# Rescheduling the first-pass weight rounding, the second half of the activation-quantise transposes, and the first-pass gate waits

A Trainium2 kernel in raw Bass, reviewed for correctness before it was run.

## The reference

~~~python
import numpy as np
import jax
import jax.numpy as jnp
def _softmax(x, axis=-1):
    return jax.nn.softmax(x, axis=axis)
def _gelu(x):
    return jax.nn.gelu(x, approximate=True)
def _silu(x):
    return jax.nn.silu(x)
def _sigmoid(x):
    return jax.nn.sigmoid(x)
def _layernorm(x, axis=-1, eps=1e-05):
    m = jnp.mean(x, axis=axis, keepdims=True)
    v = jnp.var(x, axis=axis, keepdims=True)
    return (x - m) / jnp.sqrt(v + eps)
def _scatter_add(tgt, idx, src, axis=0):
    return tgt.at[idx].add(src)
def _segment_sum(src, seg, n):
    return jax.ops.segment_sum(src, seg, n)
kernel_name = 'mk_flamingo_gated_d2_seqx_r4_019133'
def setup_inputs(seed: int=0):
    np.random.seed(seed)
    _w = jnp.asarray
    def _rec_inputs():
        import jax
        import jax.numpy as jnp
        _rk = jax.random.key(seed)
        x = 2.818e-05 + 1 * jax.random.normal(jax.random.fold_in(_rk, 1), (4, 512, 512), jnp.float32)
        _lenS = 512 - jax.random.randint(jax.random.fold_in(_rk, 7), (4,), 0, max(1, 512 // 4) + 1, jnp.int32)
        _lenS2 = 512 - jax.random.randint(jax.random.fold_in(_rk, 8), (4,), 0, max(1, 512 // 4) + 1, jnp.int32)
        _ctx_1024P = jax.random.normal(jax.random.fold_in(_rk, 11), (4, 16, 256), jnp.float32)
        _ctx_1024c = jax.random.dirichlet(jax.random.fold_in(_rk, 511), 0.3 * jnp.ones((16,), jnp.float32), (4, 512))
        _ctx_1024t = jnp.einsum('bsk,bkd->bsd', _ctx_1024c, _ctx_1024P)
        _ctx_1024t = _ctx_1024t * jax.lax.rsqrt(jnp.mean(jnp.square(_ctx_1024t)) + 1e-12) * 0.953939
        ctx_1024 = 7.22013e-05 + 1.00017 * (_ctx_1024t + 0.3 * jax.random.normal(jax.random.fold_in(_rk, 611), (4, 512, 256), jnp.float32))
        _g = jax.random.normal(jax.random.fold_in(_rk, 9001), (2, 2), jnp.float32)
        _g = jnp.sign(_g) * jnp.maximum(jnp.abs(_g), 1.0) + (_g == 0) * 1.0
        g_xattn = _g[0]
        g_ffn = _g[1]
        return (x, ctx_1024, g_xattn, g_ffn)
    x, ctx_1024, g_xattn, g_ffn = _rec_inputs()
    def _L0_xattn_setup():
        import jax, jax.numpy as jnp
        import numpy as np
        B_, L_, D_MODEL = (4, 512, 256)
        D_STATE, D_CONV, EXPAND = (16, 4, 2)
        D_INNER = EXPAND * D_MODEL
        DT_RANK = (D_MODEL + 15) // 16
        def silu(x):
            return x * jax.nn.sigmoid(x)
        key = jax.random.key(seed)
        ks = jax.random.split(key, 10)
        f32 = jnp.float32
        hidden_states = jax.random.normal(ks[0], (B_, L_, D_MODEL), dtype=f32)
        z = jax.random.normal(ks[1], (B_, D_INNER, L_), dtype=f32)
        in_proj_w = jax.random.normal(ks[2], (D_INNER, D_MODEL), dtype=f32) * 0.02
        conv_w = jax.random.normal(ks[3], (D_INNER, 1, D_CONV), dtype=f32) * 0.1
        conv_b = jax.random.normal(ks[4], (D_INNER,), dtype=f32) * 0.02
        x_proj_w = jax.random.normal(ks[5], (DT_RANK + 2 * D_STATE, D_INNER), dtype=f32) * 0.02
        dt_proj_w = jax.random.uniform(ks[6], (D_INNER, DT_RANK), dtype=f32, minval=-DT_RANK ** (-0.5), maxval=DT_RANK ** (-0.5))
        dt = jnp.exp(jax.random.uniform(ks[7], (D_INNER,), dtype=f32, minval=np.log(0.001), maxval=np.log(0.1)))
        dt_proj_b = jnp.log(jnp.expm1(dt))
        A_log = jnp.log(jnp.broadcast_to(jnp.arange(1, D_STATE + 1, dtype=f32), (D_INNER, D_STATE)))
        D = jnp.ones((D_INNER,), f32)
        return {'hidden_states': hidden_states, 'z': z, 'in_proj_w': in_proj_w, 'conv_w': conv_w, 'conv_b': conv_b, 'x_proj_w': x_proj_w, 'dt_proj_w': dt_proj_w, 'dt_proj_b': dt_proj_b, 'A_log': A_log, 'D': D}
    _L0_xattn_all = _L0_xattn_setup()
    _L0_xattn_in = {k: v for k, v in _L0_xattn_all.items() if k in ('in_proj_w', 'conv_w', 'conv_b', 'x_proj_w', 'dt_proj_w', 'dt_proj_b', 'A_log', 'D')}
    del _L0_xattn_all
    def _L0_ffn_setup():
        import jax, jax.numpy as jnp
        import numpy as np
        EPS = 1e-05
        def _bitlinear(x, w):
            rms = jax.lax.rsqrt(jnp.maximum(jnp.mean(w * w), EPS))
            w_quant = jnp.clip(jnp.round(w * rms), -1.0, 1.0) / rms
            w_quant = jax.lax.stop_gradient(w_quant - w) + w
            scale = 127.0 / jnp.maximum(jnp.max(jnp.abs(x), axis=-1, keepdims=True), EPS)
            x_quant = jnp.clip(jnp.round(x * scale), -128.0, 127.0) / scale
            x_quant = jax.lax.stop_gradient(x_quant - x) + x
            return jnp.einsum('bsd,fd->bsf', x_quant, w_quant)
        key = jax.random.key(seed)
        k1, k2, k3 = jax.random.split(key, 3)
        n_embd, d_ff = (512, 2048)
        B, S = (4, 512)
        x = jax.random.normal(k1, (B, S, n_embd), dtype=jnp.float32)
        w1 = jax.random.normal(k2, (d_ff, n_embd), dtype=jnp.float32) * 0.02
        w2 = jax.random.normal(k3, (n_embd, d_ff), dtype=jnp.float32) * 0.02
        return {'x': x, 'w1': w1, 'w2': w2}
    _L0_ffn_all = _L0_ffn_setup()
    _L0_ffn_in = {k: v for k, v in _L0_ffn_all.items() if k in ('w1', 'w2')}
    del _L0_ffn_all
    def _L1_xattn_setup():
        import jax, jax.numpy as jnp
        import numpy as np
        key = jax.random.key(seed)
        ks = jax.random.split(key, 6)
        B, L, N, C, D = (8, 128, 512, 256, 128)
        return {'teacher_logits': jax.random.normal(ks[0], (B, L, N), dtype=jnp.float32), 'teacher_features': jax.random.normal(ks[1], (B, N, C), dtype=jnp.float32), 'Wq': jax.random.normal(ks[2], (D, C), dtype=jnp.float32) * (1.0 / np.sqrt(C)), 'bq': jnp.zeros((D,), dtype=jnp.float32), 'Wk': jax.random.normal(ks[3], (D, C), dtype=jnp.float32) * (1.0 / np.sqrt(C)), 'bk': jnp.zeros((D,), dtype=jnp.float32)}
    _L1_xattn_all = _L1_xattn_setup()
    _L1_xattn_in = {k: v for k, v in _L1_xattn_all.items() if k in ('Wq', 'bq', 'Wk', 'bk')}
    del _L1_xattn_all
    def _L1_ffn_setup():
        import jax, jax.numpy as jnp
        import numpy as np
        L, N, E, H, K = (512, 8, 512, 2048, 8)
        key = jax.random.key(seed)
        ks = jax.random.split(key, 6)
        return {'x': jax.random.normal(ks[0], (L, N, E), dtype=jnp.float32), 'proj1': jax.random.normal(ks[1], (H, E), dtype=jnp.float32) * 0.02, 'proj1_bias': jax.random.normal(ks[2], (H,), dtype=jnp.float32) * 0.02, 'proj2': jax.random.normal(ks[3], (E, H), dtype=jnp.float32) * 0.02, 'proj2_bias': jax.random.normal(ks[4], (E,), dtype=jnp.float32) * 0.02, 'gate_w': jax.random.normal(ks[5], (E, K), dtype=jnp.float32)}
    _L1_ffn_all = _L1_ffn_setup()
    _L1_ffn_in = {k: v for k, v in _L1_ffn_all.items() if k in ('proj1', 'proj1_bias', 'proj2', 'proj2_bias', 'gate_w')}
    del _L1_ffn_all
    return {'x': x, 'ctx_1024': ctx_1024, 'g_xattn': g_xattn, 'g_ffn': g_ffn, 'L0_xattn_in_proj_w': _L0_xattn_in['in_proj_w'], 'L0_xattn_conv_w': _L0_xattn_in['conv_w'], 'L0_xattn_conv_b': _L0_xattn_in['conv_b'], 'L0_xattn_x_proj_w': _L0_xattn_in['x_proj_w'], 'L0_xattn_dt_proj_w': _L0_xattn_in['dt_proj_w'], 'L0_xattn_dt_proj_b': _L0_xattn_in['dt_proj_b'], 'L0_xattn_A_log': _L0_xattn_in['A_log'], 'L0_xattn_D': _L0_xattn_in['D'], 'L0_ffn_w1': _L0_ffn_in['w1'], 'L0_ffn_w2': _L0_ffn_in['w2'], 'L1_xattn_Wq': _L1_xattn_in['Wq'], 'L1_xattn_bq': _L1_xattn_in['bq'], 'L1_xattn_Wk': _L1_xattn_in['Wk'], 'L1_xattn_bk': _L1_xattn_in['bk'], 'L1_ffn_proj1': _L1_ffn_in['proj1'], 'L1_ffn_proj1_bias': _L1_ffn_in['proj1_bias'], 'L1_ffn_proj2': _L1_ffn_in['proj2'], 'L1_ffn_proj2_bias': _L1_ffn_in['proj2_bias'], 'L1_ffn_gate_w': _L1_ffn_in['gate_w']}
def reference(x, ctx_1024, g_xattn, g_ffn, L0_xattn_in_proj_w, L0_xattn_conv_w, L0_xattn_conv_b, L0_xattn_x_proj_w, L0_xattn_dt_proj_w, L0_xattn_dt_proj_b, L0_xattn_A_log, L0_xattn_D, L0_ffn_w1, L0_ffn_w2, L1_xattn_Wq, L1_xattn_bq, L1_xattn_Wk, L1_xattn_bk, L1_ffn_proj1, L1_ffn_proj1_bias, L1_ffn_proj2, L1_ffn_proj2_bias, L1_ffn_gate_w):
    import jax
    import jax.numpy as jnp
    def _L0_xattn_ref(hidden_states, z, in_proj_w, conv_w, conv_b, x_proj_w, dt_proj_w, dt_proj_b, A_log, D):
        import jax, jax.numpy as jnp
        import numpy as np
        B_, L_, D_MODEL = (4, 512, 256)
        D_STATE, D_CONV, EXPAND = (16, 4, 2)
        D_INNER = EXPAND * D_MODEL
        DT_RANK = (D_MODEL + 15) // 16
        def silu(x):
            return x * jax.nn.sigmoid(x)
        Bsz, L, _ = hidden_states.shape
        d_inner, _, d_conv = conv_w.shape
        dt_rank = dt_proj_w.shape[1]
        d_state = A_log.shape[1]
        x = jnp.einsum('bld,ed->bel', hidden_states, in_proj_w)
        xc = jax.lax.conv_general_dilated(x, conv_w, window_strides=(1,), padding=[(d_conv - 1, 0)], feature_group_count=d_inner, dimension_numbers=('NCH', 'OIH', 'NCH'))
        x = silu(xc + conv_b[None, :, None])
        x_dbl = jnp.einsum('bdl,ed->bel', x, x_proj_w)
        dt_low, Bm, Cm = jnp.split(x_dbl, [dt_rank, dt_rank + d_state], axis=1)
        dt = jnp.einsum('brl,dr->bdl', dt_low, dt_proj_w)
        dt = jax.nn.softplus(dt + dt_proj_b[None, :, None])
        A = -jnp.exp(A_log)
        dt_t = jnp.moveaxis(dt, -1, 0)
        B_t = jnp.moveaxis(Bm, -1, 0)
        C_t = jnp.moveaxis(Cm, -1, 0)
        u_t = jnp.moveaxis(x, -1, 0)
        def step(state, inp):
            d, b, c, u = inp
            dA = jnp.exp(d[..., None] * A)
            state = state * dA + (d * u)[..., None] * b[:, None, :]
            y = jnp.einsum('bdn,bn->bd', state, c)
            return (state, y)
        state0 = jnp.zeros((Bsz, d_inner, d_state), x.dtype)
        _, ys = jax.lax.scan(step, state0, (dt_t, B_t, C_t, u_t))
        y = jnp.moveaxis(ys, 0, 2)
        y = y + D[None, :, None] * x
        y = y * silu(z)
        return jnp.swapaxes(y, 1, 2)
    def _L0_ffn_ref(x, w1, w2):
        import jax, jax.numpy as jnp
        import numpy as np
        EPS = 1e-05
        def _bitlinear(x, w):
            rms = jax.lax.rsqrt(jnp.maximum(jnp.mean(w * w), EPS))
            w_quant = jnp.clip(jnp.round(w * rms), -1.0, 1.0) / rms
            w_quant = jax.lax.stop_gradient(w_quant - w) + w
            scale = 127.0 / jnp.maximum(jnp.max(jnp.abs(x), axis=-1, keepdims=True), EPS)
            x_quant = jnp.clip(jnp.round(x * scale), -128.0, 127.0) / scale
            x_quant = jax.lax.stop_gradient(x_quant - x) + x
            return jnp.einsum('bsd,fd->bsf', x_quant, w_quant)
        h = _bitlinear(x, w1)
        h = jax.nn.gelu(h, approximate=False)
        out = _bitlinear(h, w2)
        return out
    def _L1_xattn_ref(teacher_logits, teacher_features, Wq, bq, Wk, bk):
        import jax, jax.numpy as jnp
        import numpy as np
        query = jnp.einsum('bnc,dc->bnd', teacher_features, Wq) + bq
        key = jnp.einsum('bnc,dc->bnd', teacher_features, Wk) + bk
        energy = jnp.einsum('bnd,bmd->bnm', query, key)
        attention = jax.nn.softmax(energy, axis=-1)
        x_m = jnp.einsum('bln,bmn->blm', teacher_logits, attention)
        return x_m
    def _L1_ffn_ref(x, proj1, proj1_bias, proj2, proj2_bias, gate_w):
        import jax, jax.numpy as jnp
        import numpy as np
        L, N, E, H, K = (512, 8, 512, 2048, 8)
        dst = jnp.argmax(jnp.einsum('lne,ek->lnk', x, gate_w), axis=-1)
        h = jax.nn.gelu(jnp.einsum('lne,he->lnh', x, proj1) + proj1_bias, approximate=False)
        out = jnp.einsum('lnh,eh->lne', h, proj2) + proj2_bias
        del dst
        return out
    x = x + jnp.tanh(g_xattn[0]) * _L0_xattn_ref(ctx_1024, _layernorm(x, axis=-1), L0_xattn_in_proj_w, L0_xattn_conv_w, L0_xattn_conv_b, L0_xattn_x_proj_w, L0_xattn_dt_proj_w, L0_xattn_dt_proj_b, L0_xattn_A_log, L0_xattn_D)
    x = x + jnp.tanh(g_ffn[0]) * _L0_ffn_ref(_layernorm(x, axis=-1), L0_ffn_w1, L0_ffn_w2)
    x = x + jnp.tanh(g_xattn[1]) * _L1_xattn_ref(_layernorm(x, axis=-1), ctx_1024, L1_xattn_Wq, L1_xattn_bq, L1_xattn_Wk, L1_xattn_bk)
    x = x + jnp.tanh(g_ffn[1]) * _L1_ffn_ref(_layernorm(x, axis=-1), L1_ffn_proj1, L1_ffn_proj1_bias, L1_ffn_proj2, L1_ffn_proj2_bias, L1_ffn_gate_w)
    return x
_drawn_inputs = setup_inputs
def setup_inputs(seed=0):
    import zlib
    import numpy as np
    out = dict(_drawn_inputs(seed))
    spreads = {'g_ffn': (-1.0, 0.6),
     'L0_xattn_D': (1.0, 0.6),
     'L1_xattn_bq': (0.0, 0.1),
     'L1_xattn_bk': (0.0, 0.8)}
    factors = {'L0_xattn_in_proj_w': 3.761,
     'L0_xattn_conv_w': 3.779,
     'L0_xattn_conv_b': 8.0,
     'L0_xattn_x_proj_w': 8.0,
     'L0_xattn_dt_proj_w': 8.0,
     'L0_xattn_dt_proj_b': 8.0,
     'L0_xattn_A_log': 8.0,
     'L1_ffn_proj1_bias': 7.964,
     'L1_ffn_proj2_bias': 4.48}
    for name, (base, spread) in spreads.items():
        noise = np.random.default_rng([zlib.crc32(name.encode()), seed]).standard_normal(out[name].shape)
        drawn = base * np.exp(spread * noise) if base else spread * noise
        out[name] = jnp.asarray(drawn.astype(out[name].dtype))
    for name, factor in factors.items():
        out[name] = (out[name] * factor).astype(out[name].dtype)
    return out
~~~

## The kernel before

This version passed the check below.

Parts that the change does not touch are left out, as marked.

~~~python
from contextlib import ExitStack
import numpy as np
import concourse.bass as bass
from concourse import mybir
F32 = mybir.dt.float32
BF16 = mybir.dt.bfloat16
F32R = mybir.dt.float32r
ALU = mybir.AluOpType
ACT = mybir.ActivationFunctionType
AX = mybir.AxisListType
P = 128
B = 4
L = 512
D = 512
C = 256
FF = 2048
NS = 16
R = 16
TAPS = 4
T = L // P
J = D // P
KC = C // P
FT = FF // P
FC = FF // 512
HALF = 2
W = HALF * L
HN = NS * (J // HALF)
SCANBUFS = 3
DECAYBUFS = 3
RING = 4
PAD = TAPS - 1
LN_EPS = 1e-5
Q_EPS = 1e-5
MAGIC = 1.5 * 2.0 ** 23
SLOTS = 15
PC_CONVW, PC_CONVB, PC_DTB, PC_D, PC_ALOG = 0, TAPS, TAPS + 1, TAPS + 2, TAPS + 3
PC_N = TAPS + 3 + NS
SCAN_SLOTS = {4: (0, None), 5: (1, 2), 6: (3, 4), 7: (5, 6), 8: (7, 8), 9: (9, 10), 10: (11, 12), 11: (13, 14), 12: (15, None)}
QK_SLOT = 5
ATT_SLOTS = {6: 0, 7: 1, 8: 2, 9: 3}
ATT_LAST_SLOT = 10
ZSTAT_SLOT = 10
ZS_SLOT = 12
GATE_SLOT = 13
QUANT_SLOT = 14
W_SQUARE = {3: (0, (0, 1)), 4: (0, (2, 3)), 9: (1, (0, 1)), 10: (1, (2, 3))}
W_MEAN = {5: 0, 11: 1}
W_SCALE = {6: (0, (0, 1)), 7: (0, (2, 3)), 11: (1, (0, 1)), 12: (1, (2, 3))}
W_ROUND = {slot + 1: what for slot, what in W_SCALE.items()}
SUM_BANKS = (4, 5)
DT_BANKS = (0, 1, 5, 6)
FFN_UP = {5: (0, None), **{6 + i: (2 * i + 1, 2 * i + 2) for i in range(FT // 2 - 1)}, 13: (FT - 1, None)}
FFN_DOWN = {6: (0, None), **{7 + i: (2 * i + 1, 2 * i + 2) for i in range(FT // 2 - 1)}, 14: (None, FT - 1)}
def state_at(slot, which):
    return SCAN_SLOTS[slot][which] if slot in SCAN_SLOTS else None
def in_parts(ap):
    return ap.bitcast(F32R)
class Tally:
    def __init__(self, sem, per):
        self.sem, self.per, self.n = sem, per, 0
    def start(self):
        assert self.n in (0, self.per), (self.n, self.per)
        self.n = 0
    def link(self, eng, b, ins):
        self.n += 1
        ins.then_inc(self.sem, 1)
        eng.wait_ge(self.sem, b * self.per + self.n)
def program(nc, x_d, ctxT_d, ipw_d, xpw_d, dtw_d, pch_d, w1_d, w2_d, wqk_d, bqk_d, ffn_d, b1_d, b2_d, gate_d,
            ident_d, identb_d, pick_d, out_d):
    with ExitStack() as ctx:
        def sb(name, shape, dt=F32):
            return ctx.enter_context(nc.sbuf_tensor(name, shape, dt))
        def sb_mixer(name, shape, dt=F32):
            return mixer_only.enter_context(nc.sbuf_tensor(name, shape, dt))
        def sem(name):
            return ctx.enter_context(nc.semaphore(name))
        banks = [ctx.enter_context(nc.psum_tensor(f"bank{i}", [P, 512], F32)) for i in range(8)]
        ident = sb("ident", [P, P])
        identb = sb("identb", [P, P], BF16)
        pick = sb("pick", [P, 2 * NS], BF16)
        ones = sb("ones", [P, P])
        expo = sb("expo", [P, 3])
# ... lines 83 to 85 left out
        pch = sb("pch", [P, J, PC_N])
        a_neg = sb("a_neg", [P, J, NS])
        wqk = sb("wqk", [P, KC, 2, P])
        bqk = sb("bqk", [P, 2])
# ... lines 90 to 256 left out
        def _(sp):
# ... lines 258 to 269 left out
            for c in range(4):
                sp.wait_ge(s_wq, c + 1)
                sp.dma_start(stage[:, c * FF:(c + 1) * FF].rearrange("p (k f) -> p k f", k=FT // 4),
                             w2_d[c * (FF // 4):(c + 1) * (FF // 4)].rearrange("(k p) f -> p k f", p=P))\
# ... lines 274 to 300 left out
        def _(pe):
            def scan_bcast(b, n, i):
# ... lines 303 to 305 left out
                else:
                    pe.wait_ge(s_bcc, b * 2 * NS + 2 * n + i)
                pe.matmul(banks[0][:], pick[:, i * NS + n:i * NS + n + 1].broadcast_to([P, P]), xd3[:],
                          start=True, stop=True).then_inc(s_bc, 1)
# ... lines 310 to 319 left out
            def sum_halves(slot, which):
                n = state_at(slot, which)
                if n:
                    sum_half(n - 1)
                if n == NS - 1:
                    sum_half(n)
            def att_transpose(b, j):
# ... lines 327 to 330 left out
            def project(b, prev, j):
                if j == 0:
                    pe.wait_ge(s_ctx, b * 16 + 16)
                    if prev is not None:
                        pe.wait_ge(s_x1, prev * T + T)
                elif j == 1 and prev is not None:
                    pe.wait_ge(s_qT, prev * T + T)
                elif j >= 2:
                    pe.wait_ge(s_inprojc, b * J + j - 1)
                for k in range(KC):
# ... lines 341 to 348 left out
            def step_sizes(b, prev):
                pe.wait_ge(s_xd, b + 1)
                if prev is not None:
                    pe.wait_ge(s_gelu, prev * T * FC + T * FC)
                for j in range(J):
# ... lines 354 to 361 left out
            def energies(b, j):
                if j:
                    pe.wait_ge(s_att, b * J + j)
                else:
                    pe.wait_ge(s_qk, b * 2 + 2)
                pe.matmul(banks[1][:], qk[:, 0, j * P:(j + 1) * P], qk[:, 1, :],
                          start=True, stop=True).then_inc(s_emm, 1)
            def gate_transposes(b, ts):
                for t in ts:
# ... lines 371 to 377 left out
                    last.then_inc(s_yT, 1)
            def q_transposes(b, ts):
                for t in ts:
                    pe.wait_ge(s_q1, b * T + t + 1)
                    if t:
                        pe.wait_ge(s_qT, b * T + t)
                    else:
                        pe.wait_ge(s_x1, b * T + T - 1)
                    for k in range(J):
                        last = pe.transpose(bf_bank[1][:, k * P:(k + 1) * P], q1[:, t % 2, k * P:(k + 1) * P], identb[:])
                    last.then_inc(s_q1T, 1)
            def up1(b, t, cs=range(FC)):
                pe.wait_ge(s_qT, b * T + t + 1)
                for c in cs:
                    g = t * FC + c
                    if g >= 3:
                        pe.wait_ge(s_gelu, b * T * FC + g - 2)
                    elif g == 0:
                        pe.wait_ge(s_x4, b * T + 1)
                    for k in range(J):
                        last = pe.matmul(banks[4 + g % 3][:], qT[:, k, t * P:(t + 1) * P],
                                         w1q[:, k, c * 512:(c + 1) * 512], start=k == 0, stop=k == J - 1)
                    last.then_inc(s_mm1, 1)
            def down1(b, t):
                pe.wait_ge(s_ev0, b * T + t + 1)
                pe.wait_ge(s_ev1, b * T + t + 1)
                if t:
                    pe.wait_ge(s_x2, b * T + t)
                for f in range(FT):
                    last = pe.matmul(banks[7][:], hqT[:, f, :], w2q[:, f, :], start=f == 0, stop=f == FT - 1)
                last.then_inc(s_mm2, 1)
            def transpose_h(b, t):
                pe.wait_ge(s_hq, b * T + t + 1)
                for r in range(2):
                    if r == 0:
                        if t:
                            pe.wait_ge(s_ev0, b * T + t)
                    elif t >= 2:
                        pe.wait_ge(s_xnTc, b * 2 * T + t - 1)
                    elif t:
                        pe.wait_ge(s_ev1, b * T + t)
                    for i in range(FT // 2):
                        f = r * (FT // 2) + i
                        last = pe.transpose(bf_bank[2 + r][:, i * P:(i + 1) * P], hq[:, f * P:(f + 1) * P],
                                            identb[:])
                    last.then_inc(s_hqT, 1)
            def norm_transpose(b, i):
                bank = 3 if i < T else 2 + i % 2
                pe.wait_ge(s_xn, b * 2 * T + i + 1)
                if i < T:
# ... lines 428 to 448 left out
            def f_up(b, f):
                if f is None:
                    return
                if f >= 2:
                    pe.wait_ge(s_fgelu, b * FT + f - 1)
                else:
                    pe.wait_ge(s_xnTc, b * 2 * T + 2 * T)
                pe.wait_ge(s_ring[f % RING], (b * (FT // RING) + f // RING + 1) * 16)
# ... lines 457 to 460 left out
            def f_down(b, f):
                if f is None:
                    return
                pe.wait_ge(s_fgelu, b * FT + f + 1)
# ... lines 465 to 470 left out
            def product(bank, parts, first, last):
                for i, (weights, moving) in enumerate(parts):
                    out = pe.matmul(bank[:], in_parts(weights), in_parts(moving),
                                    start=first and i == 0, stop=last and i == len(parts) - 1)
                return out
            def tail_up(b, f):
# ... lines 477 to 502 left out
            def middle(b, m, prev, scans, rest):
                if not rest:
                    pe.wait_ge(s_const, const_wait)
                    pe.wait_ge(s_ones, 2)
# ... lines 507 to 523 left out
                if scans:
                    scan_bcast(m, 0, 0)
                if rest:
                    norm_transpose(b, 2)
                    attend(b, 1)
                if scans:
                    scan_bcast(m, 0, 1)
                if rest:
                    norm_transpose(b, 3)
                    attend(b, 2)
            def pass_(b, scans, rest=True):
                m, prev = (b + 1, b) if rest else (0, None)
                for slot in range(SLOTS if scans else 5):
                    ups, downs = FFN_UP.get(slot, (None, None)), FFN_DOWN.get(slot, (None, None))
                    if slot == 3:
                        middle(b, m, prev, scans, rest)
                    if rest and slot == 0:
                        up1(b, 0)
                    if scans and slot == 0:
                        project(m, prev, 0)
                    if rest:
                        if slot < 2:
                            up1(b, slot + 1)
                        if slot == 4:
                            norm_transpose(b, 4)
                            attend(b, 3)
                            norm_transpose(b, 5)
                    if scans:
                        if slot == 0:
                            project(m, prev, 1)
                            project(m, prev, 2)
                        if slot == 1:
                            project(m, prev, 3)
                        bcast_next(m, slot, 0, 0)
                        if slot in ATT_SLOTS and ATT_SLOTS[slot]:
                            att_transpose(m, ATT_SLOTS[slot] - 1)
                        if slot == ATT_LAST_SLOT:
# ... lines 561 to 565 left out
                    if rest:
# ... lines 567 to 572 left out
                        f_up(b, ups[0])
                    else:
                        weights(slot)
                    if scans:
                        bcast_next(m, slot, 0, 1)
# ... lines 578 to 581 left out
                    if rest:
                        if slot == 4:
                            norm_transpose(b, 7)
                        f_up(b, ups[1])
                    else:
                        sum_halves(slot, 0)
                    if scans:
                        bcast_next(m, slot, 1, 0)
                        if slot == GATE_SLOT:
                            gate_transposes(m, (2, 3))
                    if rest:
                        f_down(b, downs[0])
                    if scans:
                        bcast_next(m, slot, 1, 1)
                        if slot == QUANT_SLOT:
                            q_transposes(m, (0, 1))
                    if rest:
                        f_down(b, downs[1])
                    else:
                        sum_halves(slot, 1)
                    if scans and slot == QUANT_SLOT:
                        q_transposes(m, (2, 3))
                if not scans:
                    tail(b)
            def weights(slot):
                if slot in W_MEAN:
                    weight_mean(W_MEAN[slot])
            def weight_mean(i):
                pe.wait_ge(s_wsq, 4 * i + 4)
                for c in range(4):
                    last = pe.matmul(banks[3][:, i:i + 1], ones[:], wsum[:, i, c:c + 1], start=c == 0, stop=c == 3)
                last.then_inc(s_wmean, 1)
            pe.wait_ge(s_first, first_wait)
            pass_(None, True, rest=False)
            pe.wait_ge(s_wq, 8)
            with pe.Fori(0, B - 1) as i:
                pass_(i, True)
            pass_(B - 1, False)
        @block.scalar
        def _(act):
            def copy_bc(b, n, i):
                dst = (bcast, ccast)[i]
                act.wait_ge(s_bc, b * 2 * NS + 2 * n + i + 1)
                if n >= 2:
                    if i:
                        act.wait_ge(s_hc, b * HN + 2 * (n - 1))
                    else:
                        act.wait_ge(s_dbu, b * NS + n - 1)
                        act.wait_ge(s_dbuP, b * NS + n - 1)
                act.activation(dst[:, n % 2, :], banks[0][:], ACT.Copy).then_inc(s_bcc, 1)
            def copy_next(b, slot, which, i):
                n = state_at(slot, which)
                if n is not None and n + 1 < NS:
                    copy_bc(b, n + 1, i)
            def decay_half(b, s):
                if s >= DECAYBUFS:
                    act.wait_ge(s_scan, b * HN + s - DECAYBUFS + 1)
                n, p = divmod(s, 2)
                if n == 0:
# ... lines 641 to 645 left out
            def decays(b, slot, which, part):
                n = state_at(slot, which)
                if n is not None:
                    if n == 0 and part == 0:
                        decay_half(b, 0)
                    if 2 * n + 1 + part < HN:
                        decay_half(b, 2 * n + 1 + part)
            def project_copy(b, prev, j):
                act.wait_ge(s_inproj, b * J + j + 1)
                if j >= 2:
                    act.wait_ge(s_conv, b * J + j - 1)
                elif prev is not None and j == 0:
                    act.wait_ge(s_y, prev * 2 + 2)
                    act.wait_ge(s_yT, prev * T + T)
# ... lines 660 to 665 left out
            def low_rank_copy(b, prev):
                act.wait_ge(s_xdbl, b + 1)
                if prev is not None:
                    act.wait_ge(s_bc, prev * 2 * NS + 2 * NS)
                act.activation(xd[:], banks[0][:], ACT.Copy)
                act.activation(xd3[:], banks[0][:], ACT.Copy).then_inc(s_xd, 1)
            def softplus(b, prev):
                if prev is not None:
                    act.wait_ge(s_acc, prev * HN + HN)
                for j in range(J):
                    act.wait_ge(s_dtmm, b * J + j + 1)
# ... lines 677 to 686 left out
            def first_copy(b, prev, i):
                if i:
                    act.wait_ge(s_split, b + 1)
                elif prev is not None:
                    act.wait_ge(s_dbu, prev * NS + NS)
                    act.wait_ge(s_dbuP, prev * NS + NS)
                copy_bc(b, 0, i)
            def weight_high(b, f):
# ... lines 695 to 698 left out
            def tail(b):
                act.wait_ge(s_scan, B * HN)
                act.wait_ge(s_dbu, B * NS)
                act.wait_ge(s_dbuP, B * NS)
                weight_high(b, 0)
                weight_high(b, 1)
# ... lines 705 to 715 left out
            def middle(b, m, prev, scans, rest):
                if not rest:
                    set_up()
                    weights(3)
                if rest:
                    gelu1(b, 3)
# ... lines 722 to 737 left out
            def att_copy(b, prev, j):
                act.wait_ge(s_eT, b * J + j + 1)
                if prev is not None:
                    act.wait_ge(s_xm, prev * T + T)
                act.activation(attT[:, :, j * P:(j + 1) * P], banks[1][:].rearrange("p (k m) -> p k m", k=J),
# ... lines 743 to 752 left out
            def gates_silu(b):
                act.wait_ge(s_emm, b * J + J)
                for j in range(J):
                    act.wait_ge(s_zrs, b * J + j + 1)
                    act.activation(zs[j // HALF][:, j % HALF, :], xres[:, j, :], ACT.Silu, scale=zst[:, j, 9:10],
                                   bias=zst[:, j, 10:11]).then_inc(s_zs, 1)
            def q_copy(b, ts):
                for t in ts:
                    act.wait_ge(s_q1T, b * T + t + 1)
# ... lines 762 to 764 left out
            def gelu1(b, t):
                for c in range(FC):
                    g = t * FC + c
                    act.wait_ge(s_mm1, b * T * FC + g + 1)
                    if c == 0 and t >= 2:
                        act.wait_ge(s_hq, b * T + t - 1)
                    act.activation(h[t % 2][:, c * 512:(c + 1) * 512], banks[4 + g % 3][:], ACT.Gelu,
                                   scale=mst[:, t, 13:14]).then_inc(s_gelu, 1)
            def norm_copy(b, i, parts=False):
                act.wait_ge(s_xnT, b * 2 * T + i + 1)
                t = i % T
                if i >= T:
                    act.wait_ge(s_xm, b * T + t + 1)
                bank = 3 if i < T else 2 + i % 2
                if parts:
                    act.activation(in_parts(x_high[:, :, t * P:(t + 1) * P]),
# ... lines 781 to 786 left out
                    act.wait_ge(s_mm2, b * T + t)
                act.activation(hqT[:, 0:FT // 2, :], bf_bank[2].rearrange("p (f l) -> p f l", l=P),
                               ACT.Copy).then_inc(s_ev0, 1)
                act.wait_ge(s_hqT, b * 2 * T + 2 * t + 2)
                act.activation(hqT[:, FT // 2:, :], bf_bank[3].rearrange("p (f l) -> p f l", l=P),
                               ACT.Copy).then_inc(s_ev1, 1)
            def f_gelu(b, f):
                act.wait_ge(s_fmm1, b * FT + f + 1)
                if f >= 4:
                    act.wait_ge(s_fmm2, b * FT + f - 3)
                act.activation(hT[:, f % 4, :], banks[2 + f % 2][:], ACT.Gelu, bias=b1[:, f:f + 1]).then_inc(s_fgelu, 1)
            def pass_(b, scans, rest=True):
                m, prev = (b + 1, b) if rest else (0, None)
                for slot in range(SLOTS if scans else 5):
                    if slot == 3:
                        middle(b, m, prev, scans, rest)
                    if rest and slot == 0:
                        gelu1(b, 0)
                    if scans and slot == 0:
                        project_copy(m, prev, 0)
                    if rest and slot == 4:
                        norm_copy(b, 4, not scans)
                    if scans and slot == 4:
                        decays(m, slot, 0, 0)
                        decays(m, slot, 0, 1)
                    if rest:
                        if slot < 2:
                            gelu1(b, slot + 1)
                        if slot == 4:
                            norm_copy(b, 5, not scans)
                    if scans:
                        if slot == 0:
                            project_copy(m, prev, 1)
                            project_copy(m, prev, 2)
                        if slot == 1:
                            project_copy(m, prev, 3)
                        copy_next(m, slot, 0, 0)
                        if slot in ATT_SLOTS and ATT_SLOTS[slot]:
                            att_copy(m, prev, ATT_SLOTS[slot] - 1)
                        if slot == ATT_LAST_SLOT:
# ... lines 827 to 831 left out
                    if rest:
                        if slot < 2:
                            h_copy(b, slot)
                        if slot == 4:
                            norm_copy(b, 6, not scans)
                    elif slot != 3:
                        weights(slot)
                    if scans:
                        if slot == 1:
# ... lines 841 to 844 left out
                        if slot in ATT_SLOTS:
                            energy_exp(m, ATT_SLOTS[slot])
                        if slot == QK_SLOT:
                            qk_copy(m, prev, 1)
                    if rest:
                        if slot == 4:
                            norm_copy(b, 7, not scans)
                        for f in FFN_UP.get(slot, ()):
                            if f is not None:
                                f_gelu(b, f)
                    if scans:
                        copy_next(m, slot, 1, 0)
                        decays(m, slot, 1, 0)
                        copy_next(m, slot, 1, 1)
                        decays(m, slot, 1, 1)
                        if slot == ZS_SLOT:
                            gates_silu(m)
                        if slot == QUANT_SLOT:
                            q_copy(m, range(T))
                    if not rest:
                        weights_last(slot)
                if not scans:
                    tail(b)
            def weights(slot):
                if slot in W_SQUARE:
                    square(*W_SQUARE[slot])
                if slot in W_MEAN:
                    mean(W_MEAN[slot])
            def weights_last(slot):
                if slot in W_ROUND:
                    quantise(*W_ROUND[slot])
                if slot in W_SCALE:
                    scale(*W_SCALE[slot])
            def set_up():
                act.wait_ge(s_const, const_wait)
                act.activation(gates[:], gates[:], ACT.Tanh).then_inc(s_gates, 1)
                act.activation(a_neg[:], pch[:, :, PC_ALOG:], ACT.Exp).then_inc(s_aneg, 1)
# ... lines 882 to 885 left out
            def square(i, cs):
                junk = (w1q if i == 0 else w2q)[:].rearrange("p a b -> p (a b)")
                for c in cs:
                    act.wait_ge(s_stage2[c] if i else s_stage, 16)
                    act.activation(junk[:, c * FF:(c + 1) * FF], stage[:, c * FF:(c + 1) * FF], ACT.Square,
                                   accum_out=wsum[:, i, c:c + 1]).then_inc(s_wsq, 1)
# ... lines 892 to 900 left out
            def quantise(i, cs):
                dst = (w1q if i == 0 else w2q)[:].rearrange("p a b -> p (a b)")
                for c in cs:
                    act.wait_ge(s_wclip, 4 * i + c + 1)
                    act.activation(dst[:, c * FF:(c + 1) * FF], stage[:, c * FF:(c + 1) * FF], ACT.Copy,
                                   bias=-MAGIC).then_inc(s_wq, 1)
            act.wait_ge(s_first, first_wait)
            pass_(None, True, rest=False)
# ... lines 909 to 912 left out
        def _(dve):
            def half_step(b, prev, n, p):
# ... lines 915 to 918 left out
                if p == 0:
                    dve.wait_ge(s_bcc, b * 2 * NS + 2 * n + 1)
                    if s >= SCANBUFS and prev is None:
                        dve.wait_ge(s_sum, (s - SCANBUFS + 1) // 2)
                    elif s >= SCANBUFS:
                        dve.wait_ge(s_acc, b * HN + s - SCANBUFS + 1)
                    dve.tensor_tensor(w3, du[:, js, :], bcast[:, n % 2, :].unsqueeze(1).broadcast_to([P, HALF, L]),
                                      ALU.mult).then_inc(s_dbu, 1)
                    dve.wait_ge(s_dbu, b * NS + n + 1)
                else:
                    dve.wait_ge(s_dbuP, b * NS + n + 1)
                dve.wait_ge(s_decay, b * HN + s + 1)
                dve.tensor_tensor_scan(flat, decay[:, s % DECAYBUFS, :, :].rearrange("p a l -> p (a l)"), flat, 0.0,
                                       ALU.mult, ALU.add).then_inc(s_scan, 1)
                dve.wait_ge(s_scan, b * HN + s + 1)
                dve.wait_ge(s_bcc, b * 2 * NS + 2 * n + 2)
                dve.tensor_tensor(w3, w3, ccast[:, n % 2, :].unsqueeze(1).broadcast_to([P, HALF, L]),
                                  ALU.mult).then_inc(s_hc, 1)
            def convolve(b, j):
# ... lines 938 to 940 left out
                for k in range(TAPS - 1):
                    ins = dve.scalar_tensor_tensor(u[:, j, :], xpad[:, j % 2, k:k + L], pch[:, j, k:k + 1],
                                                   u[:, j, :], ALU.mult, ALU.add)
                    if k < TAPS - 2:
                        dve_p.link(dve, b, ins)
                    else:
                        ins.then_inc(s_conv, 1)
            def split(b):
# ... lines 949 to 971 left out
            def weight_low(f):
                dve.wait_ge(s_whigh, f + 1)
                if f == 0:
                    dve.wait_ge(s_acc, B * HN)
                dve.tensor_tensor(in_parts(w_low[:, f % 3, :]), ring[:, f % RING, :], w_high[:, f % 3, :],
                                  ALU.subtract).then_inc(s_wlow, 1)
# ... lines 978 to 991 left out
            def middle(b, m, scans, rest):
                if not rest:
                    gate_bias()
                if rest:
# ... lines 996 to 1023 left out
            def half(b, prev, slot, which, p):
                if state_at(slot, which) is not None:
                    half_step(b, prev, state_at(slot, which), p)
            def energy_max(b, slot):
                if slot in ATT_SLOTS:
                    j = ATT_SLOTS[slot]
                    dve.wait_ge(s_emm, b * J + j + 1)
                    dve.tensor_reduce(ast[:, j, 0:1], banks[1][:], AX.X, ALU.max, negate=True).then_inc(s_emax, 1)
            def mixer_last(b, prev, slot):
                if slot == ZSTAT_SLOT:
                    dve.wait_ge(s_x, b * 16 + 16)
                    for j in range(J):
                        dve_m.link(dve, b, dve.bn_stats(zst[:, j, 0:6], xres[:, j, :]))
                        carry_wait(dve, "dve")
                        dve.bn_aggr(zst[:, j, 6:8], zst[:, j, 0:6]).then_inc(s_zst, 1)
                if slot in ATT_SLOTS:
                    att_probs(b, slot)
                if slot == GATE_SLOT:
                    for p in range(2):
                        js = slice(p * HALF, (p + 1) * HALF)
                        dve.wait_ge(s_zs, b * J + (p + 1) * HALF)
                        dve.wait_ge(s_acc, HN if prev is None else b * HN + HN - 1 + p)
                        if prev is None and p:
                            for q in range(HALF):
                                dve_w.link(dve, 0, dve.tensor_tensor(u[:, HALF + q, :], u[:, HALF + q, :],
                                                                     banks[SUM_BANKS[q]][:], ALU.add))
                        dve.tensor_tensor(u[:, js, :], u[:, js, :], zs[p][:, :, :], ALU.mult).then_inc(s_y, 1)
                    for t in range(T):
                        first_sum(b, t)
                        if t == T - 2:
                            quantise(b, 0)
                if slot == QUANT_SLOT:
                    for t in range(1, T):
                        quantise(b, t)
            def first_sum(b, t):
                dve.wait_ge(s_yT, b * T + t + 1)
                dve.scalar_tensor_tensor(xres[:, t, :], banks[(t + 1) % 2][:], gates[:, 0:1], xres[:, t, :],
                                         ALU.mult, ALU.add).then_inc(s_x1, 1)
                dve.wait_ge(s_x1, b * T + t + 1)
                dve_m.link(dve, b, dve.bn_stats(mst[:, t, 0:6], xres[:, t, :]))
# ... lines 1064 to 1143 left out
            def weight_clip(i, c):
                w = stage[:, c * FF:(c + 1) * FF]
                dve.wait_ge(s_wscaled, 4 * i + c + 1)
                dve.tensor_scalar(w, w, MAGIC - 1.0, MAGIC + 1.0, ALU.max, ALU.min).then_inc(s_wclip, 1)
            def weights(slot):
                if slot in W_ROUND:
                    i, cs = W_ROUND[slot]
                    for c in cs:
                        weight_clip(i, c)
            def pass_(b, scans, rest=True):
                m, prev = (b + 1, b) if rest else (0, None)
                if rest:
                    dve_f.start()
                if scans:
                    dve_m.start()
                for slot in range(SLOTS if scans else 5):
# ... lines 1160 to 1163 left out
                            h_scale(b, slot)
                        if slot == 4:
                            norm_apply(b, 5)
                            third(b, 2)
                    if scans:
                        if slot == 0:
                            convolve(m, 0)
                        if slot == 1:
                            convolve(m, 2)
                        half(m, prev, slot, 0, 0)
                    if rest:
                        if slot < 2:
                            h_quant(b, slot)
                        if slot == 1:
                            second(b, 0)
                        if slot == 4:
                            norm_apply(b, 6)
                            third(b, 3)
                    else:
                        weights(slot)
                    if scans:
                        if slot == 0:
                            convolve(m, 1)
                        if slot == 1:
                            convolve(m, 3)
                        half(m, prev, slot, 0, 1)
                        energy_max(m, slot)
                    if rest:
                        if slot == 4:
                            norm_apply(b, 7)
                    if scans:
                        half(m, prev, slot, 1, 0)
                        half(m, prev, slot, 1, 1)
                        mixer_last(m, prev, slot)
                    if rest and slot == SLOTS - 1:
                        fourth(b)
                if not scans:
                    tail(b)
                    fourth(b)
            pass_(None, True, rest=False)
            with dve.Fori(0, B - 1) as i:
                pass_(i, True)
            pass_(B - 1, False)
        @block.gpsimd
        def _(pool):
            def softplus_log(b):
                for p in range(2):
                    pool.wait_ge(s_sptmp, b * 2 + p + 1)
                    pool.tensor_tensor(sptmp[p], work[:, p, :, :], sptmp[p], ALU.subtract).then_inc(s_log, 1)
            def start_sum(b, prev):
                for j in range(J):
                    if j % HALF == 0:
                        pool.wait_ge(s_du, b * 2 + j // HALF + 1)
                    carry_wait(pool, "pool")
                    pool.tensor_scalar(u[:, j, :], u[:, j, :], pch[:, j, PC_D:PC_D + 1], 1.0,
# ... lines 1219 to 1235 left out
            def rsqrt(tally, b, tmp, var, eps, out, last=None):
                carry_wait(pool, "pool")
                tally.link(pool, b, pool.tensor_scalar(tmp, var, eps, 1.0, ALU.add, ALU.mult))
                ins = pool.tensor_tensor(out, tmp, expo[:, 0:1], ALU.pow)
                if last is None:
                    tally.link(pool, b, ins)
                else:
                    ins.then_inc(last, 1)
            def state_input(b, prev, n):
                s = 2 * n + 1
                pool.wait_ge(s_bcc, b * 2 * NS + 2 * n + 1)
                if s >= SCANBUFS:
                    pool.wait_ge(s_acc, n if prev is None else b * HN + s - SCANBUFS + 1)
                pool.tensor_tensor(work[:, s % SCANBUFS, :, :], du[:, HALF:, :],
                                   bcast[:, n % 2, :].unsqueeze(1).broadcast_to([P, HALF, L]), ALU.mult)\
                    .then_inc(s_dbuP, 1)
            def accumulate(b, prev, n, p):
                s = 2 * n + p
                js = slice(p * HALF, (p + 1) * HALF)
                if prev is None and p:
                    if n == NS - 1:
                        pool.wait_ge(s_sum, NS)
                        pool.sem_inc(s_acc, NS)
                    return
                pool.wait_ge(s_hc, b * HN + s + 1)
                if n:
                    pool.wait_ge(s_acc, n if prev is None else b * HN + s - 1)
                pool.tensor_tensor(u[:, js, :], u[:, js, :], work[:, s % SCANBUFS, :, :], ALU.add).then_inc(s_acc, 1)
            def half(b, prev, slot, which, p):
                n = state_at(slot, which)
                if n is not None:
                    accumulate(b, prev, n, p)
                    if p == 0 and n + 1 < NS:
                        state_input(b, prev, n + 1)
            def mixer_last(b, slot):
# ... lines 1271 to 1303 left out
            def weight_rms(i):
# ... lines 1305 to 1312 left out
                else:
                    pool.wait_ge(s_gates, 1)
                    carry_wait(pool, "pool")
                    pool.tensor_scalar(st[:, 3:4], st[:, 2:3], 1.0, gates[:, 2:3], ALU.mult, ALU.mult)\
                        .then_inc(s_wstat, 1)
            def weights(slot):
                if slot in W_MEAN:
                    weight_rms(W_MEAN[slot])
# ... lines 1321 to 1361 left out
def kernel(x, ctx_1024, g_xattn, g_ffn, L0_xattn_in_proj_w, L0_xattn_conv_w, L0_xattn_conv_b, L0_xattn_x_proj_w,
# ... lines 1363 to 1400 left out
    args = [nc.dram_tensor(name, a.shape, mybir.dt.from_np(a.dtype), kind="ExternalInput").ap()
            for name, a in arrays.items()]
    out = nc.dram_tensor("out_dram", (B, L, D), F32, kind="ExternalOutput").ap()
# ... lines 1404 to 1407 left out
~~~

## The change

The change shortens the seam between one pass and the next. Rounding of the last two w2 chunks moves to the end of the first pass, and PE starts the first FFN once w1 is ready, waiting for w2 only at its first down projection. Transposes and copies of quantised tiles 2 and 3 move behind the next batch's first up projection, so PE and ACT start it sooner. In the first pass, the gate product for the lower half waits only for that half's sixteen accumulations.

~~~diff
--- before.py
+++ after.py
@@ -44,9 +44,9 @@
 GATE_SLOT = 13
 QUANT_SLOT = 14
 W_SQUARE = {3: (0, (0, 1)), 4: (0, (2, 3)), 9: (1, (0, 1)), 10: (1, (2, 3))}
 W_MEAN = {5: 0, 11: 1}
-W_SCALE = {6: (0, (0, 1)), 7: (0, (2, 3)), 11: (1, (0, 1)), 12: (1, (2, 3))}
+W_SCALE = {6: (0, (0, 1)), 7: (0, (2, 3)), 11: (1, (0, 1)), 13: (1, (2, 3))}
 W_ROUND = {slot + 1: what for slot, what in W_SCALE.items()}
 SUM_BANKS = (4, 5)
 DT_BANKS = (0, 1, 5, 6)
 FFN_UP = {5: (0, None), **{6 + i: (2 * i + 1, 2 * i + 2) for i in range(FT // 2 - 1)}, 13: (FT - 1, None)}
@@ -402,8 +402,10 @@
                 pe.wait_ge(s_ev0, b * T + t + 1)
                 pe.wait_ge(s_ev1, b * T + t + 1)
                 if t:
                     pe.wait_ge(s_x2, b * T + t)
+                else:
+                    pe.wait_ge(s_wq, 8)
                 for f in range(FT):
                     last = pe.matmul(banks[7][:], hqT[:, f, :], w2q[:, f, :], start=f == 0, stop=f == FT - 1)
                 last.then_inc(s_mm2, 1)
             def transpose_h(b, t):
@@ -538,8 +540,9 @@
                     if slot == 3:
                         middle(b, m, prev, scans, rest)
                     if rest and slot == 0:
                         up1(b, 0)
+                        q_transposes(b, (2, 3))
                     if scans and slot == 0:
                         project(m, prev, 0)
                     if rest:
                         if slot < 2:
@@ -598,10 +601,8 @@
                     if rest:
                         f_down(b, downs[1])
                     else:
                         sum_halves(slot, 1)
-                    if scans and slot == QUANT_SLOT:
-                        q_transposes(m, (2, 3))
                 if not scans:
                     tail(b)
             def weights(slot):
                 if slot in W_MEAN:
@@ -612,9 +613,9 @@
                     last = pe.matmul(banks[3][:, i:i + 1], ones[:], wsum[:, i, c:c + 1], start=c == 0, stop=c == 3)
                 last.then_inc(s_wmean, 1)
             pe.wait_ge(s_first, first_wait)
             pass_(None, True, rest=False)
-            pe.wait_ge(s_wq, 8)
+            pe.wait_ge(s_wq, 4)
             with pe.Fori(0, B - 1) as i:
                 pass_(i, True)
             pass_(B - 1, False)
         @block.scalar
@@ -801,8 +802,9 @@
                     if slot == 3:
                         middle(b, m, prev, scans, rest)
                     if rest and slot == 0:
                         gelu1(b, 0)
+                        q_copy(b, (2, 3))
                     if scans and slot == 0:
                         project_copy(m, prev, 0)
                     if rest and slot == 4:
                         norm_copy(b, 4, not scans)
@@ -859,9 +861,9 @@
                         decays(m, slot, 1, 1)
                         if slot == ZS_SLOT:
                             gates_silu(m)
                         if slot == QUANT_SLOT:
-                            q_copy(m, range(T))
+                            q_copy(m, (0, 1))
                     if not rest:
                         weights_last(slot)
                 if not scans:
                     tail(b)
@@ -1041,9 +1043,9 @@
                 if slot == GATE_SLOT:
                     for p in range(2):
                         js = slice(p * HALF, (p + 1) * HALF)
                         dve.wait_ge(s_zs, b * J + (p + 1) * HALF)
-                        dve.wait_ge(s_acc, HN if prev is None else b * HN + HN - 1 + p)
+                        dve.wait_ge(s_acc, NS * (p + 1) if prev is None else b * HN + HN - 1 + p)
                         if prev is None and p:
                             for q in range(HALF):
                                 dve_w.link(dve, 0, dve.tensor_tensor(u[:, HALF + q, :], u[:, HALF + q, :],
                                                                      banks[SUM_BANKS[q]][:], ALU.add))
@@ -1178,9 +1180,9 @@
                             second(b, 0)
                         if slot == 4:
                             norm_apply(b, 6)
                             third(b, 3)
-                    else:
+                    elif slot != SLOTS - 1:
                         weights(slot)
                     if scans:
                         if slot == 0:
                             convolve(m, 1)
@@ -1196,8 +1198,10 @@
                         half(m, prev, slot, 1, 1)
                         mixer_last(m, prev, slot)
                     if rest and slot == SLOTS - 1:
                         fourth(b)
+                    if not rest and slot == SLOTS - 1:
+                        weights(slot)
                 if not scans:
                     tail(b)
                     fourth(b)
             pass_(None, True, rest=False)
~~~

## The check

The check is the build for the chip, then a run in the instruction-level simulator with its race detector on. The run must end, and the outputs must be finite and agree with the reference within bounds. The ways it can end:

A. it passes
B. a data race: two accesses to the same memory (SBUF, PSUM or DRAM) that nothing orders, a PSUM bank conflict among them
C. a semaphore race: a wait that different increments can meet, or an increment or clear that is not ordered with a wait and can change what the wait sees
D. deadlock or hang: instructions wait on each other for ever, whether the build finds the cycle, the simulator stops, or the run times out
E. NaN or inf turns up in an output or on the way
F. wrong values: finite, but they differ from the reference by more than the check allows
G. a read of memory that was never written or still holds another tile's data, or an access out of bounds
H. the build refuses the kernel: no space, an operand or instruction that the hardware rules do not allow, or a check of the builder such as low-precision accumulation
I. the chip stops the program with an error

## The review, before the run

**w2 rounding.** `W_SCALE` now has 13 and `W_ROUND` has 14, which is inside `SLOTS = 15`. ACT scales chunks 2 and 3 in slot 13. DVE clips them after `mixer_last` in slot 14. ACT's `quantise` waits for `s_wclip` 7 and 8 after `q_copy(m, (0, 1))`. DVE reaches the clips once `q_transposes(m, (0, 1))` has run, and that waits only for ACT's earlier copies and DVE's own earlier steps (`s_q1`, `s_x1`). There is no cycle.

**w1q and w2q.** `s_wq` is 4 when w1 is rounded and 8 when w2 is. All increments come from ACT in order. `up1` reads only `w1q` after 4. `down1` reads `w2q` after `pe.wait_ge(s_wq, 8)` at t=0, which orders later tiles too. Safe.

**Moved transposes.** Every batch gets tiles 0 and 1 in its scan pass and tiles 2 and 3 in slot 0 of its FFN pass, including `pass_(B - 1, False)`. PE runs `up1(b,0)`, transposes, `project(m,0)`. ACT runs `gelu1(b,0)`, `q_copy`, `project_copy(m,0)`. The orders match. The g=3 matmul waits for the first gelu, which needs only g=0. Tile 2 waits for `s_qT` b·4+2, already supplied by the earlier slot 14.

**Bank 1 and q1.** `project` j=1 still waits for `s_qT` prev·4+4, so bank 1 is drained before reuse. Quantising tiles 2 and 3 reuses `q1` slots freed by transposes 0 and 1, which remain in slot 14. The next batch's writes to `q1` come many ordered steps later. ACT's copies into `qT` columns 256 to 511 are disjoint from the columns `up1(b,0)` reads.

**Banks 4 to 6.** `up1` keeps its `s_x4` wait. The first-pass DVE reads of `SUM_BANKS` precede `quantise(b,0)`, hence `s_qT`. Safe on the visible lines. The omitted lines that seed `s_x4` and write `mst[:, t, 13:14]` are not changed.

**s_acc in the first pass: least trusted.** The new wait for p=0 is `NS * (p + 1)`, which is 16. The lower half contributes sixteen +1 increments, each attached to a Pool `tensor_tensor` that writes `u[:, 0:2]`. The upper half contributes one `pool.sem_inc(s_acc, NS)` after `pool.wait_ge(s_sum, NS)`.

At n=15 Pool issues the last lower accumulation after `s_hc` 31. It then meets the p=1 branch, waits for `s_sum` 16 and issues the +16. No `pool.wait_ge(s_acc, NS)` stands between them.

The `s_sum` chain runs through DVE's p=1 product and PE's sum, and neither needs the sixteenth accumulation. `state_input(15)` waits only for `s_acc` 15. The Trainium skill's page "PSUM — Partial Sum Buffer" says that a sequencer-only increment can fire while an earlier engine instruction is still in flight.

So the count can go 15 to 31, and DVE's wait for 16 is met without the last accumulation. DVE would then execute `u[:, js, :] * zs[p]` while Pool still adds into the same `u`. The old wait for `HN` = 32 needed 16 + 16 and could be met in only one way.

In likely timing, DVE's two weight clips in slot 12 plus a scan and a product give Pool time to finish. Wrong values are therefore unlikely, but nothing guarantees the order. The remaining doubt is whether the detector treats Pool's `sem_inc` as ordered behind Pool's datapath work. Later passes wait for b·32+31 on in-order datapath increments, which is a different case.

**Build and numerics.** No shape, dtype or allocation changes, and the arithmetic is the same.

Chances: A 0.37, B 0.07, C 0.48, D 0.03, E 0.005, F 0.015, G 0.015, H 0.01, I 0.005.

Forecast: C

## The result

The version failed with a semaphore race.

~~~text
SemaphoreRace: Pool (I-5044) increments semaphore 151:s_acc from 16 to 32 and is not ordered after DVE (I-3713)'s wait for it >= 16, which can be met by Pool (I-5042) (incremented it to 16) and also by this update: on hardware the wait may pass after either.
~~~

## The repair

A later version passed the same check. Against the failing version:

~~~diff
--- before.py
+++ after.py
@@ -1038,19 +1038,25 @@
                         dve_m.link(dve, b, dve.bn_stats(zst[:, j, 0:6], xres[:, j, :]))
                         carry_wait(dve, "dve")
                         dve.bn_aggr(zst[:, j, 6:8], zst[:, j, 0:6]).then_inc(s_zst, 1)
                 if slot in ATT_SLOTS:
                     att_probs(b, slot)
                 if slot == GATE_SLOT:
                     for p in range(2):
                         js = slice(p * HALF, (p + 1) * HALF)
                         dve.wait_ge(s_zs, b * J + (p + 1) * HALF)
-                        dve.wait_ge(s_acc, NS * (p + 1) if prev is None else b * HN + HN - 1 + p)
+                        if prev is not None:
+                            dve.wait_ge(s_acc, b * HN + HN - 1 + p)
+                        elif p:
+                            dve.wait_ge(s_sum, NS)
+                            dve.wait_ge(s_accin, J)
+                        else:
+                            dve.wait_ge(s_acc, NS)
                         if prev is None and p:
                             for q in range(HALF):
                                 dve_w.link(dve, 0, dve.tensor_tensor(u[:, HALF + q, :], u[:, HALF + q, :],
                                                                      banks[SUM_BANKS[q]][:], ALU.add))
                         dve.tensor_tensor(u[:, js, :], u[:, js, :], zs[p][:, :, :], ALU.mult).then_inc(s_y, 1)
                     for t in range(T):
                         first_sum(b, t)
                         if t == T - 2:
                             quantise(b, 0)
@@ -1253,18 +1259,19 @@
                 pool.tensor_tensor(work[:, s % SCANBUFS, :, :], du[:, HALF:, :],
                                    bcast[:, n % 2, :].unsqueeze(1).broadcast_to([P, HALF, L]), ALU.mult)\
                     .then_inc(s_dbuP, 1)
             def accumulate(b, prev, n, p):
                 s = 2 * n + p
                 js = slice(p * HALF, (p + 1) * HALF)
                 if prev is None and p:
                     if n == NS - 1:
                         pool.wait_ge(s_sum, NS)
+                        pool.wait_ge(s_y, 1)
                         pool.sem_inc(s_acc, NS)
                     return
                 pool.wait_ge(s_hc, b * HN + s + 1)
                 if n:
                     pool.wait_ge(s_acc, n if prev is None else b * HN + s - 1)
                 pool.tensor_tensor(u[:, js, :], u[:, js, :], work[:, s % SCANBUFS, :, :], ALU.add).then_inc(s_acc, 1)
             def half(b, prev, slot, which, p):
                 n = state_at(slot, which)
                 if n is not None:
~~~

## Which parts matter

Each of these was run through the same check:

- only the part of the repair at lines 1047 to 1047 (from `dve.wait_ge(s_acc, NS * (p + 1) if prev is None else b * HN + HN - 1 +`) of the failing version: failed with a semaphore race, as before
- only the part of the repair at lines 1262 to 1262 (from `pool.sem_inc(s_acc, NS)`) of the failing version: passed the check

## Why

**The fault.** In the first pass `s_acc` has two kinds of increment, and the changed wait can be met by either.

The lower half of `u` gets sixteen Pool additions, each ending in `.then_inc(s_acc, 1)`. The upper half is summed on PE. Pool stands in for its sixteen counts with one update: `pool.wait_ge(s_sum, NS)` and then `pool.sem_inc(s_acc, NS)`.

The old gate wait was `HN if prev is None`, which is 32. All 16 + 16 counts were needed, so no part of them could meet it. The new wait is `NS * (p + 1)`, which is 16 for p=0. Sixteen counts can come from the sixteen additions. They can also come from fifteen additions plus the bulk 16, which takes the count from 15 to 31.

**What does not order them.** At n = NS - 1, Pool issues the last lower addition, which increments `s_acc` to 16. It then enters the p=1 branch, whose only wait is on `s_sum`. That semaphore follows DVE's upper-half product and PE's sum, and no printed line makes either of those wait for the last lower addition. Nothing makes the bulk update wait for DVE to have passed its wait for 16.

The tool names these three events: `Pool (I-5042) (incremented it to 16)`, the update `from 16 to 32`, and `DVE (I-3713)'s wait for it >= 16`. In the simulated order the last addition's count came first. The report says that on hardware the wait may pass after either.

**The same threshold style that passes.** In later passes DVE waits for `b * HN + HN - 1 + p`, which is 31 counts into the pass for p=0. Pool's thirty-second increment does not wait for that DVE wait either, yet these lines passed before the change. There both increments ride on Pool's datapath instructions. This fits the Trainium skill's "PSUM — Partial Sum Buffer", which separates increments attached to engine instructions, fired at completion, from semaphore operations run on the sequencer. The checker's exact rule is not printed.

**The repair.** The part that counts is `pool.wait_ge(s_y, 1)` before `pool.sem_inc(s_acc, NS)`. `s_y` reaches 1 only when DVE's p=0 gate product completes, and that product follows the wait for 16. The bulk update therefore cannot help to meet that wait, and 16 then means sixteen finished additions.

This part alone passed, with DVE still waiting for 16 and then 32. There is no deadlock. DVE passes the wait for 16 on the sixteen additions and multiplies. Pool then adds 16, and DVE passes the wait for 32. This is a cure, because it supplies the missing order.

The DVE part alone failed as before. It still has `dve.wait_ge(s_acc, NS)` and leaves the bulk update free. Its p=1 waits on `s_sum` and `s_accin` stop the upper gate product from depending on the bulk update, but the check does not need them.

**The rest of the change.** The first reported failure does not involve the moved `q_transposes` and `q_copy`, the later `W_SCALE` slot, or the split `s_wq` wait. They remain in the version with the Pool part alone, which passed.

**Not settled.** No run shows wrong values from this fault. Restoring the wait for `HN` in place of the Pool part was not run.

## On a chip

Harm is possible on a chip but unlikely: if the bulk `sem_inc` landed while the sixteenth lower addition was in flight, DVE could multiply `u` by `zs` before that addition had finished. The possibility rests on the PSUM skill page's statement that a sequencer's increment can fire before earlier engine work completes. The low likelihood rests on the code, where DVE's two clips, a scan and a product, followed by PE's sum, normally leave Pool time to finish; no chip run is shown.

## The review in hindsight

The forecast of C was right, and so was its cause. The deciding step was to list every source of `s_acc` in the first pass and find that "So the count can go 15 to 31, and DVE's wait for 16 is met without the last accumulation." It also checked that the `s_sum` chain does not depend on the last lower addition, and compared this with the old wait for 32, which needed all the counts.

The review left open "whether the detector treats Pool's `sem_inc` as ordered behind Pool's datapath work". The run's message says that the wait may pass after either increment, so Pool's program order did not satisfy the detector here. The tool words the fault as the update not being ordered after DVE's wait, which points straight at the cure of making Pool wait for DVE's gate product. The parts the review closed as safe are also in the version that passed with the Pool part alone.

## What to carry to other kernels

When a wait's threshold is lowered, list every increment of that semaphore and ask whether any other subset of them reaches the new number. A bulk catch-up increment that was harmless under a wait for the full total can meet a wait for a part of it. Program order behind the last datapath increment was not enough here: in the version that passed, the bulk update waits for something that happens after the partial wait. In the shown runs, holding back the update cured the race, while changing the waits around it and keeping the partial wait did not.
